# A change to a kernel

A Trainium2 kernel in Tile for eight cores. Each change is traced through the code before it is run; then its result is given, and at the end why.

## The inputs

From the reference program:

~~~python
kernel_name = 'mk_xattn_seq_d1_seqx_r4_661fa9'
~~~

The reference program's inputs, by name, type and shape, before any split over the cores:

~~~text
x: bfloat16 [32, 256, 256]
ctx_768: bfloat16 [32, 256, 192]
L0_xattn_Wq1: bfloat16 [256, 1024]
L0_xattn_Wk1: bfloat16 [256, 1024]
L0_xattn_Wv1: bfloat16 [256, 1024]
L0_xattn_Wo1: bfloat16 [1024, 256]
L0_xattn_bo1: bfloat16 [256]
L0_xattn_Wq2: bfloat16 [256, 1024]
L0_xattn_Wk2: bfloat16 [192, 1024]
L0_xattn_Wv2: bfloat16 [192, 1024]
L0_xattn_Wo2: bfloat16 [1024, 256]
L0_xattn_bo2: bfloat16 [256]
L0_xattn_Wp: bfloat16 [256, 2048]
L0_xattn_bp: bfloat16 [2048]
L0_xattn_W2: bfloat16 [1024, 256]
L0_xattn_b2: bfloat16 [256]
L0_xattn_g1: bfloat16 [256]
L0_xattn_be1: bfloat16 [256]
L0_xattn_g2: bfloat16 [256]
L0_xattn_be2: bfloat16 [256]
L0_xattn_g3: bfloat16 [256]
L0_xattn_be3: bfloat16 [256]
~~~

## The kernel

This version passes the check below.

~~~python
import concourse.bass as bass
from concourse import mybir
from concourse.libnrt import PhysicalAddress, get_dma_mask_from_physical, logical_to_physical_core_id
from concourse.masks import make_identity
ACT = mybir.ActivationFunctionType
ALU = mybir.AluOpType
F32 = mybir.dt.float32
BF = mybir.dt.bfloat16
NB = 4
H = 16
EPS = 1e-5
P = "L0_xattn_"
GROUPS = ((0, 1, 2), (3, 4, 5), (6, 7))
def input_shard_spec():
    c = ("core_a", "core_b", "hbm")
    return {"x": (c, None, None), "ctx_768": (c, None, None)}
def kernel(tc, ins, outs):
    nc = tc.nc
    out = outs[0]
    pe, act, dve, pool, sp = nc.tensor, nc.scalar, nc.vector, nc.gpsimd, nc.sync
    with (
        tc.sbuf_pool(name="const", bufs=1) as cp,
        tc.sbuf_pool(name="work", bufs=2) as wp,
        tc.sbuf_pool(name="att", bufs=2) as ap_,
    ):
        psum = {}
        with tc.block(name="main", schedule_with_timeline_sim=True):
            everyone = [list(range(8))]
            every = cp.tile([128, 8, NB, 512], BF, name="every")
            counts = cp.tile([128, 8], F32, name="counts")
            x_sb = cp.tile([128, NB, 2, 256], BF, name="x_sb")
            c_sb = cp.tile([128, NB, 2, 384], BF, name="c_sb")
            mine = x_sb
            def xload(b):
                sp.dma_start(out=x_sb[:, b], in_=ins["x"][b].rearrange("(t p) d -> p t d", p=128))
            def cload(b, eng=sp, c0=0):
                eng.dma_start(out=c_sb[:, b, :, c0:c0 + 192], in_=ins["ctx_768"][b].rearrange("(t p) d -> p t d", p=128))
            def wload(name, eng, kp=128, split=1, later=False):
                w = ins[P + name]
                K, N = w.shape
                t = cp.tile([kp, K // kp, N], BF, name="w_" + name)
                n = N // split
                def part(s):
                    eng.dma_start(out=t[:, :, s * n:(s + 1) * n],
                                  in_=w[:, s * n:(s + 1) * n].rearrange("(k p) n -> p k n", p=kp))
                if later:
                    return t, [lambda s=s: part(s) for s in range(split)]
                for s in range(split):
                    part(s)
                return t
            def halfload(name):
                w = ins[P + name]
                t = cp.tile([128, 3, w.shape[1]], BF, name="w_" + name)
                sp.dma_start(out=t[:, 0], in_=w[0:128])
                sp.dma_start(out=t[0:64, 1], in_=w[128:192])
                sp.dma_start(out=t[64:128, 1], in_=w[0:64])
                sp.dma_start(out=t[:, 2], in_=w[64:192])
                return t
            def colload(name, n, eng):
                t0 = cp.tile([128, n], BF, name="cb_" + name)
                with nc.allow_non_contiguous_dma(reason="tiny column vectors"):
                    eng.dma_start(out=t0[:], in_=ins[P + name][:].rearrange("(k p) -> p k", p=128))
                t = cp.tile([128, n], F32, name="cf_" + name)
                pool.tensor_copy(t[:], t0[:])
                return t
            def rowload(name, eng):
                t = cp.tile([128, 256], BF, name="rb_" + name)
                eng.dma_start(out=t[:], in_=ins[P + name][:].partition_broadcast(128))
                return t
            xload(0)
            cload(0, act)
            g1 = colload("g1", 2, sp)
            be1 = colload("be1", 2, act)
            ident = cp.tile([128, 128], BF, name="ident")
            zeros = wp.tile([128, 512], BF, name="zeros", tag="ge", bufs=3)
            dve.memset(zeros[:], 0.0)
            make_identity(nc, ident[:])
            mhalf = cp.tile([128, 2], F32, name="mhalf")
            dve.memset(mhalf[:], -0.5)
            Wk2a = ap_.tile([96, 2, 1024], BF, name="Wk2a", tag="kT2")
            sp.dma_start(out=Wk2a[:], in_=ins[P + "Wk2"].rearrange("(k p) n -> p k n", p=96))
            Wq1, q_halves = wload("Wq1", act, split=2, later=True)
            Wk1, k_halves = wload("Wk1", sp, split=2, later=True)
            for q_half, k_half in zip(q_halves, k_halves):
                q_half()
                k_half()
            Wv1 = wload("Wv1", act)
            xload(1)
            cload(0, c0=192)
            Wv2 = halfload("Wv2")
            Wo1 = wload("Wo1", sp)
            bo1 = rowload("bo1", sp)
            g2, be2 = colload("g2", 2, sp), colload("be2", 2, sp)
            Wq2 = wload("Wq2", sp)
            xload(2)
            cload(1)
            cload(1, c0=192)
            Wk2 = halfload("Wk2")
            bo2 = rowload("bo2", sp)
            Wo2 = wload("Wo2", sp)
            g3, be3 = colload("g3", 2, sp), colload("be3", 2, sp)
            xload(3)
            for b in (2, 3):
                cload(b)
                cload(b, c0=192)
            Wp = wload("Wp", sp)
            W2 = wload("W2", sp)
            bp = colload("bp", 16, sp)
            b2 = rowload("b2", sp)
            x1s = {}
            xb = cp.tile([128, NB, 2, 256], F32, name="xb")
            x2b = xb
            h3T = cp.tile([128, 2, NB * 256], BF, name="h3T")
            att_in, oTs = {}, {}
            rcs = cp.tile([128, NB, 2, 8, 4], F32, name="rcs")
            def evac(o, i, who):
                if who[0] == "a":
                    act.copy(o, i)
                else:
                    dve.tensor_copy(o, i)
            with tc.psum_pool(name="ps", bufs=1) as ps, tc.manual_schedule(engines={mybir.EngineType.PE}):
                def fill(dt=F32):
                    return psum["fill"](dt)
                psum["fill"] = lambda dt: ps.tile([128, 512 if dt == F32 else 1024], dt, name="f", tag="f", bufs=4)
                psum["s"] = lambda: ps.tile([128, 2, 2, 256], F32, name="s", tag="s", bufs=2)
                def ln_stats(src, eng=dve, half=False):
                    mv = wp.tile([128, 2, 2], F32, name="mv", bufs=4)
                    for t in range(2):
                        st = wp.tile([128, 6], F32, name="st", bufs=4)
                        dve.bn_stats(st[:], src[:, t])
                        dve.bn_aggr(mv[:, t], st[:])
                    ve = wp.tile([128, 2], F32, name="ve", bufs=4)
                    quick = dve if eng is dve else pool
                    rs = wp.tile([128, 2], F32, name="rs", bufs=4)
                    quick.tensor_scalar_add(ve[:], mv[:, :, 1], EPS)
                    pool.tensor_tensor(rs[:], ve[:], mhalf[:], ALU.pow)
                    h = wp.tile([128, 2, 256], BF, name="h", bufs=5)
                    for t in range(2):
                        e = dve if half and t == 0 else eng
                        e.tensor_scalar(h[:, t], src[:, t], mv[:, t, 0:1], rs[:, t:t + 1], ALU.subtract, ALU.mult)
                    return h
                def ln_T(h, g, be, hT, col0):
                    pt = fill(BF)
                    for k in range(2):
                        for t in range(2):
                            c0 = k * 256 + t * 128
                            pe.transpose(pt[:, c0:c0 + 128], h[:, t, k * 128:(k + 1) * 128], ident[:])
                    for k in range(2):
                        dve.tensor_scalar(hT[:, k, col0:col0 + 256], pt[:, k * 256:(k + 1) * 256],
                                          g[:, k:k + 1], be[:, k:k + 1], ALU.mult, ALU.add)
                def projT(W, rhs, dst):
                    def one(j, who):
                        pt = fill()
                        for m in range(2):
                            mm = 2 * j + m
                            for k in range(2):
                                pe.matmul(pt[:, m * 256:(m + 1) * 256], W[:, k, mm * 128:(mm + 1) * 128], rhs[:, k],
                                          start=(k == 0), stop=(k == 1))
                        evac(dst[:, 2 * j:2 * j + 2].rearrange("p a b -> p (a b)"), pt[:], who)
                    return [(0.525, lambda who, j=j: one(j, who)) for j in range(4)]
                def projV(W, lhs, dst):
                    def one(t, half, who):
                        pt = fill()
                        for k in range(2):
                            pe.matmul(pt[:], lhs[:, k, t * 128:(t + 1) * 128], W[:, k, half * 512:(half + 1) * 512],
                                      start=(k == 0), stop=(k == 1))
                        evac(dst[:, t, half * 8:half * 8 + 8, 0:64], pt[:].rearrange("p (h d) -> p h d", d=64), who)
                    return [(0.525, lambda who, t=t, half=half: one(t, half, who)) for half in range(2) for t in range(2)]
                def pair():
                    return [fill() for g in range(2)]
                def halves(W, s, g):
                    return W[64 * g:64 * g + 64, s]
                def evac2(outs, pts, who):
                    for o, pt, e in zip(outs, pts, who):
                        evac(o, pt, e)
                def projT2(W, cT, dst):
                    def one(j, who):
                        pts = pair()
                        for m in range(2):
                            for s in range(3):
                                for g in range(2):
                                    mm = 4 * j + 2 * g + m
                                    pe.matmul(pts[g][:, m * 256:(m + 1) * 256], halves(W, s, g)[:, mm * 128:(mm + 1) * 128],
                                              halves(cT, s, g), start=(s == 0), stop=(s == 2))
                        evac2([dst[:, 4 * j + 2 * g:4 * j + 2 * g + 2].rearrange("p a b -> p (a b)") for g in range(2)],
                              [pt[:] for pt in pts], who)
                    return [(0.79, lambda who, j=j: one(j, who)) for j in range(2)]
                def projV2(W, cT, dst):
                    def one(half, who):
                        pts = pair()
                        for s in range(3):
                            for g in range(2):
                                pe.matmul(pts[g][:], halves(cT, s, g)[:, g * 128:(g + 1) * 128],
                                          halves(W, s, g)[:, half * 512:(half + 1) * 512], start=(s == 0), stop=(s == 2))
                        evac2([dst[:, g, half * 8:half * 8 + 8, 0:64] for g in range(2)],
                              [pt[:].rearrange("p (h d) -> p h d", d=64) for pt in pts], who)
                    return [(0.79, lambda who, half=half: one(half, who)) for half in range(2)]
                def ctx_T(c, cT):
                    pt = fill(BF)
                    for t in range(2):
                        for s in range(3):
                            c0 = s * 256 + t * 128
                            pe.transpose(pt[:, c0:c0 + 128], c[:, t, s * 128:(s + 1) * 128], ident[:])
                    dve.tensor_copy(cT[:].rearrange("p a b -> p (a b)"), pt[:, 0:768])
                def newV(name):
                    V = ap_.tile([128, 2, H, 65], BF, name=name)
                    pool.memset(V[:, :, :, 64:65], 1.0)
                    return V
                hA = {}
                def normalize_x(b):
                    hA[b] = ln_stats(x_sb[:, b], pool if b else dve, b == 1)
                    for t in range(2):
                        pool.tensor_tensor(xb[:, b, t], x_sb[:, b, t], bo1[:], ALU.add)
                def stA(b):
                    h = hA.pop(b)
                    hT = wp.tile([128, 2, 256], BF, name="hT")
                    qT = ap_.tile([128, 8, 256], BF, name="qT")
                    kT = ap_.tile([128, 8, 256], BF, name="kT")
                    V = newV("V")
                    att_in[b, 1] = (qT, kT, V)
                    qs, ks, vs = projT(Wq1, hT, qT), projT(Wk1, hT, kT), projV(Wv1, hT, V)
                    return [(0.26, lambda who: ln_T(h, g1, be1, hT, 0))] + qs + ks + vs
                def stK0():
                    cT = wp.tile([96, 2, 256], BF, name="cT")
                    qT = ap_.tile([128, 8, 256], BF, name="qT2")
                    kT = ap_.tile([128, 8, 256], BF, name="kT2")
                    V = newV("V2")
                    att_in[0, 2] = (qT, kT, V)
                    def ct(who):
                        pt = fill(BF)
                        for t in range(2):
                            for k in range(2):
                                c0 = k * 256 + t * 128
                                pe.transpose(pt[0:96, c0:c0 + 128], c_sb[:, 0, t, k * 96:(k + 1) * 96], ident[:])
                        dve.tensor_copy(cT[:].rearrange("p a b -> p (a b)"), pt[0:96, 0:512])
                    return [(0.26, ct)] + projT(Wk2a, cT, kT)
                def stKV2(b):
                    cT = wp.tile([128, 3, 256], BF, name="cT3", tag="cT")
                    if b:
                        qT = ap_.tile([128, 8, 256], BF, name="qT2")
                        kT = ap_.tile([128, 8, 256], BF, name="kT2")
                        att_in[b, 2] = (qT, kT, newV("V2"))
                    qT, kT, V = att_in[b, 2]
                    return [(0.4, lambda who: ctx_T(c_sb[:, b], cT))] + projT2(Wk2, cT, kT) + projV2(Wv2, cT, V)
                def oproj(oT, Wo, qt, resid, dst):
                    pt = fill()
                    for c in range(8):
                        pe.matmul(pt[:, 0:256], oT[:, c, qt * 128:(qt + 1) * 128], Wo[:, c], start=(c == 0), stop=(c == 7))
                    dve.tensor_tensor(dst[:, qt], pt[:, 0:256], resid[:, qt], ALU.add)
                def stO1(b, hs):
                    x1 = wp.tile([128, 2, 256], F32, name="x1", bufs=3)
                    def o(qt):
                        oproj(oTs[b, 1], Wo1, qt, xb[:, b], x1)
                        if qt == 1:
                            hs["h"] = ln_stats(x1, pool if b else dve)
                            x1b = wp.tile([128, 2, 256], F32, name="x1b", bufs=3)
                            for t in range(2):
                                pool.tensor_tensor(x1b[:, t], x1[:, t], bo2[:], ALU.add)
                            x1s[b] = x1b
                    return [(1.05, lambda who: o(0)), (1.05, lambda who: o(1))]
                def stQ2(b, hs):
                    h2T = wp.tile([128, 2, 256], BF, name="h2T")
                    return [(0.26, lambda who: ln_T(hs["h"], g2, be2, h2T, 0))] + projT(Wq2, h2T, att_in[b, 2][0])
                def stO2(b, hs):
                    x2 = wp.tile([128, 2, 256], F32, name="x2")
                    def stats():
                        hs["h"] = ln_stats(x2, pool if b < 2 else dve)
                        for t in range(2):
                            pool.tensor_tensor(x2b[:, b, t], x2[:, t], b2[:], ALU.add)
                    def o(qt):
                        oproj(oTs[b, 2], Wo2, qt, x1s[b], x2)
                        if qt == 1 and b != 2:
                            stats()
                    hs["stats"] = stats
                    return [(1.05, lambda who: o(0)), (1.05, lambda who: o(1)),
                            (0.26, lambda who: ln_T(hs["h"], g3, be3, h3T, b * 256))]
                def du_S(b, layer, j, between):
                    qT, kT, V = att_in[b, layer]
                    Es = []
                    for i in range(2):
                        S = ps.tile([128, 2, 2, 256], F32, name="s", tag="s", bufs=2)
                        p = 2 * j + i
                        for kt in range(2):
                            for h in range(2):
                                pe.matmul(S[:, h, kt], kT[64 * h:64 * h + 64, p, kt * 128:(kt + 1) * 128],
                                          qT[64 * h:64 * h + 64, p], start=True, stop=True)
                        E = ap_.tile([128, 2, 2, 256], BF, name="E", bufs=4)
                        act.activation(E[:].rearrange("p h k q -> p (h k q)"), S[:].rearrange("p h k q -> p (h k q)"),
                                       ACT.Exp, scale=0.125)
                        Es.append(E)
                        if i == 0:
                            between()
                    return Es
                def du_PV(b, layer, p, E):
                    V = att_in[b, layer][2]
                    pv = ps.tile([128, 512], F32, name="pv", tag="f", bufs=4)
                    for qt in range(2):
                        for h in range(2):
                            c0 = (2 * qt + h) * 65
                            for kt in range(2):
                                pe.matmul(pv[:, c0:c0 + 65], E[:, h, kt, qt * 128:(qt + 1) * 128], V[:, kt, 2 * p + h],
                                          start=(kt == 0), stop=(kt == 1))
                    v3 = pv[:, 0:260].rearrange("p (a d) -> p a d", d=65)
                    rc = rcs[:, b, layer - 1, p]
                    dve.reciprocal(rc, v3[:, :, 64])
                    o = ap_.tile([128, 2, 128], BF, name="o", bufs=4)
                    dve.tensor_tensor(o[:].rearrange("p q (h d) -> p (q h) d", d=64), v3[:, :, 0:64],
                                      rc.unsqueeze(2).broadcast_to([128, 4, 64]), ALU.mult)
                    return o
                def du_T_halves(units):
                    tts = [fill(BF), fill(BF)]
                    for i, (b, layer, p, o) in enumerate(units):
                        for qt in range(2):
                            for g in range(2):
                                r = slice(64 * g, 64 * g + 64)
                                pe.transpose(tts[g][:, (2 * i + qt) * 64:(2 * i + qt) * 64 + 64], o[r, qt], ident[r, r])
                    b, layer, p, _ = units[0]
                    if p == 0:
                        oTs[b, layer] = ap_.tile([128, 8, 256], BF, name="oT", bufs=3)
                    o4 = oTs[b, layer][:, p:p + 2].rearrange("p a (t g r) -> p g (a t) r", g=2, r=64)
                    for g in range(2):
                        dve.tensor_copy(o4[:, g], tts[g][:, 0:256].rearrange("p (a r) -> p a r", r=64))
                def du_T(units):
                    tt = fill(BF)
                    for i, (b, layer, p, o) in enumerate(units):
                        for qt in range(2):
                            pe.transpose(tt[:, i * 256 + qt * 128:i * 256 + (qt + 1) * 128], o[:, qt], ident[:])
                    b, layer, p, _ = units[0]
                    if p == 0:
                        oTs[b, layer] = ap_.tile([128, 8, 256], BF, name="oT", bufs=3)
                    dve.tensor_copy(oTs[b, layer][:, p:p + 2].rearrange("p a b -> p (a b)"), tt[:, 0:512])
                load = {"a": 0.0, "v": 0.0}
                def run(item, who=None):
                    cost, f, kind = item
                    if kind == "k":
                        load["a"] += 0.48
                        load["v"] += 0.6
                        f("va")
                        return
                    if kind != "e":
                        f("v")
                        load["v"] += {"t": 0.7, "c": 0.9, "o": 1.2}[kind]
                        return
                    who = who or min("av", key=lambda e: load[e] - (0.6 if e == "a" else 0))
                    load[who] += 0.48 if who == "a" else 0.6
                    f(who)
                SLOTS = [(0, 1), (1, 1), (0, 2), (2, 1), (3, 1), (1, 2), (2, 2), (3, 2)]
                start = {k: 4 * i for i, k in enumerate(SLOTS)}
                todo = []
                def add(release, deadline, units, kind, get):
                    todo.append([release, deadline, len(todo), units, kind, get])
                issued = {}
                lazy, hs3 = {}, {}
                def part(key, make, i):
                    def get():
                        if key not in lazy:
                            lazy[key] = make()
                        return lazy[key][i]
                    get.key, get.first = key, i == 0
                    return get
                def proj_deadlines(s):
                    return [s - 1.6, s - 0.6, s + 0.4, s + 1.4], [s, s, s + 2, s + 2]
                for b in range(NB):
                    s1, s2 = start[b, 1], start[b, 2]
                    mk = lambda b=b: stA(b)
                    r1 = start[b - 2, 1] + 5 if b >= 2 else -9
                    dk, dv = proj_deadlines(s1)
                    add(r1 - 1, s1 - 2 if b else -5, 0.5, "t", part(("A", b), mk, 0))
                    for j in range(4):
                        first = b == 0 and j == 0
                        add(r1, -3 if first else dk[j], 1, "e", part(("A", b), mk, 1 + j))
                        add(r1, -2.8 if first else dk[j], 1, "e", part(("A", b), mk, 5 + j))
                        add(r1, dv[j], 1, "e", part(("A", b), mk, 9 + j))
                    mk = lambda b=b: stKV2(b)
                    r2 = start[b - 2, 2] + 5 if b >= 2 else -9
                    if b == 0:
                        mk0 = lambda: stK0()
                        add(-9, -6, 0.5, "c", part(("K0", 0), mk0, 0))
                        for j in range(4):
                            add(-9, (-4, -2.5, -2.4, s2 + 1.4)[j], 1, "e", part(("K0", 0), mk0, 1 + j))
                    add(r2 - 1 if b else 5, s2 - 3, 0.8, "c", part(("K", b), mk, 0))
                    for j in range(2):
                        if b:
                            add(r2, s2 + (-1, 1)[j], 1.5, "k", part(("K", b), mk, 1 + j))
                        add(r2, s2 + (0, 2)[j], 1.5, "k", part(("K", b), mk, 3 + j))
                    hs = {}
                    mo = lambda b=b, hs=hs: stO1(b, hs)
                    mq = lambda b=b, hs=hs, kv=part(("K" if b else "K0", b), lambda b=b: stKV2(b) if b else stK0(), 0): kv() and stQ2(b, hs)
                    add(s1 + 5, max(s1 + 5, s2 - 6), 2, "o", part(("O", b), mo, 0))
                    add(s1 + 5, max(s1 + 5, s2 - 6), 2, "o", part(("O", b), mo, 1))
                    add(s1 + 6, max(s1 + 6, s2 - 3), 0.5, "t", part(("Q", b), mq, 0))
                    for j in range(4):
                        add(s1 + 7, s2 + j - 2.6, 1, "e", part(("Q", b), mq, 1 + j))
                    hs = hs3[b] = {}
                    mp = lambda b=b, hs=hs: stO2(b, hs)
                    add(s2 + 5, (s2 + 6 if b else 20), 2, "o", part(("P", b), mp, 0))
                    add(s2 + 5, (s2 + 7 if b else 21), 2, "o", part(("P", b), mp, 1))
                    add(s2 + 8, s2 + 10, 0.5, "t", part(("P", b), mp, 2))
                order = {"A": 0, "K": 0, "Q": 0, "O": 0, "P": 0}
                now = [-9]
                def settled(t, i):
                    key = ("O" if t[5].key[0] == "Q" else "P", t[5].key[1])
                    return t[4] != "t" or t[5].key[0] == "A" or (
                        not any(u[4] == "o" and u[5].key == key for u in todo) and issued.get(key, 99) <= i - (1 if t[5].key == ("Q", 0) else 2))
                def pick(i, budget):
                    got = []
                    while True:
                        paired = any(t[4] == "k" for t in got)
                        ready = sorted((t for t in todo if t[0] <= i and (t[4] not in "ek" or t[5].key in issued) and settled(t, i)
                                        and not (paired and t[4] == "k")
                                        and not (t[1] > i and t[4] in "tck" and any(u[4] in "tck" for u in got))), key=lambda t: (t[1], t[2]))
                        if not ready or (ready[0][1] > i and sum(t[3] for t in got) + ready[0][3] > budget + 0.3):
                            break
                        todo.remove(ready[0])
                        got.append(ready[0])
                        if ready[0][4] == "o":
                            issued[ready[0][5].key] = i
                    return got
                def fills_for(i, last):
                    units = sum(t[3] for t in todo if t[0] <= last)
                    got = pick(i, units / (last + 1 - i))
                    rank = {"k": 3, "e": 0, "o": 1, "c": 2, "t": 2}
                    got.sort(key=lambda t: rank[t[4]])
                    return [(t[3], t[5], t[4]) for t in got]
                def issue(t, who=None):
                    cost, get, kind = t
                    issued[get.key] = now[0]
                    run((cost, get()[1], kind), who)
                pend = {}
                def du(spec, fills):
                    fills = list(fills)
                    for e in load:
                        load[e] = max(0.0, load[e] - 3.9)
                    pairs = [f for f in fills if f[2] == "k"]
                    fills = [f for f in fills if f[2] != "k"]
                    def between():
                        for f in pairs:
                            issue(f)
                    Es = du_S(*spec, between) if spec else None
                    if Es:
                        load["a"] += 1.85
                    first = [f for f in fills if f[2] == "e"]
                    def one(who):
                        if first:
                            f = first.pop(0)
                            fills.remove(f)
                            issue(f, who)
                        elif any(f[2] == "g" for f in fills):
                            f = next(f for f in fills if f[2] == "g")
                            fills.remove(f)
                            f[1]()
                    if "T" in pend:
                        (du_T if pairs or not Es else du_T_halves)(pend.pop("T"))
                        load["v"] += 0.35
                    one("v")
                    prev = pend.pop("E", None)
                    Ts = []
                    if prev:
                        pb, pl, pj, pE = prev
                        for k in range(2):
                            Ts.append((pb, pl, 2 * pj + k, du_PV(pb, pl, 2 * pj + k, pE[k])))
                            load["v"] += 0.45
                    for f in fills:
                        if f[2] == "g":
                            f[1]()
                        else:
                            issue(f)
                    if Ts:
                        pend["T"] = Ts
                    if Es:
                        pend["E"] = (*spec, Es)
                warm = fill()
                for _ in range(9):
                    pe.matmul(warm[:], zeros[:, 0:128], zeros[:], start=True, stop=True)
                normalize_x(0)
                stA0 = part(("A", 0), lambda: stA(0), 0)
                stA0()
                pre = sorted((t for t in todo if t[1] < -1.7), key=lambda t: (t[1], t[2]))
                for t in pre:
                    todo.remove(t)
                    issue((t[3], t[5], t[4]))
                n_du = 4 * len(SLOTS)
                for i, (b, layer) in enumerate(SLOTS):
                    for j in range(4):
                        now[0] = 4 * i + j
                        if now[0] in (1, 4, 7):
                            normalize_x((1, 4, 7).index(now[0]) + 1)
                            load["v"] += 0.8
                        ff = fills_for(4 * i + j, n_du - 1)
                        print('DU', 4*i+j, [(f[1].key, f[2]) for f in ff])
                        du((b, layer, j), ff)
                def geglu(fT, t0, n, lo, ms=range(8), between=()):
                    rhs = [h3T[:, k, t0:t0 + n] for k in range(2)]
                    for m in ms:
                        pg, pa = psum["s"]()[:, 0].rearrange("p k q -> p (k q)"), psum["fill"](F32)
                        for half, pt in ((1, pg), (0, pa)):
                            mm = m + 8 * half
                            for k in range(2):
                                pe.matmul(pt[:, 0:n], Wp[:, k, mm * 128:(mm + 1) * 128], rhs[k],
                                          start=(k == 0), stop=(k == 1))
                        ge = wp.tile([128, 512], BF, name="ge", bufs=3)
                        act.activation(ge[:, 0:n], pg[:, 0:n], ACT.Gelu, bias=bp[:, 8 + m:9 + m])
                        dve.scalar_tensor_tensor(fT[m // 4][:, m % 4, lo:lo + n], pa[:, 0:n], bp[:, m:m + 1], ge[:, 0:n], ALU.add, ALU.mult)
                        for f in between[m:m + 1]:
                            f()
                def down(b, fT, lo, tiles=(0, 1)):
                    py = []
                    def step(i):
                        if i == 0:
                            py.append(psum["fill"](F32))
                        pt, n = py[0], len(tiles)
                        for k in range(i * n, i * n + n):
                            t, c = tiles[k // 8], k % 8
                            pe.matmul(pt[:, t * 256:t * 256 + 256], fT[c // 4][:, c % 4, lo + t * 128:lo + t * 128 + 128], W2[:, c],
                                      start=(c == 0), stop=(c == 7))
                        if i == 7:
                            w = slice(tiles[0] * 256, tiles[-1] * 256 + 256)
                            dve.tensor_tensor(mine[:, b].rearrange("p t d -> p (t d)")[:, w], pt[:, w],
                                              x2b[:, b].rearrange("p t d -> p (t d)")[:, w], ALU.add)
                    return [lambda i=i: step(i) for i in range(8)]
                def run_all(steps):
                    for f in steps:
                        f()
                def by_two(steps):
                    return [lambda i=i: run_all(steps[i:i + 2]) for i in range(0, len(steps), 2)]
                def newf():
                    return [ap_.tile([128, 4, 512], BF, name="f" + tag, tag=tag) for tag in ("qT", "kT")]
                def rest_of_geglu(fT, ln=None):
                    run_all(down(0, fT, 0))
                    d = by_two(down(1, fT, 256, (0,)) + down(1, fT, 256, (1,)))
                    geglu(fT, 512, 256, 0, range(4), d)
                    if ln:
                        ln("v")
                    geglu(fT, 512, 256, 0, range(4, 8), d)
                    geglu(fT, 768, 128, 256, range(8), by_two(down(2, fT, 0, (0,)) + down(2, fT, 0, (1,))))
                    geglu(fT, 896, 128, 384, range(8), by_two(down(3, fT, 256, (0,))))
                    run_all(down(3, fT, 256, (1,)))
                fT = newf()
                gq = [(2, lambda m=m: geglu(fT, 0, 512, 0, m), "g") for m in ((0, 1), (2, 3), (4, 5), (6, 7))]
                left = {b: [t[5]()[1] for t in sorted(todo, key=lambda t: t[2]) if t[5].key[1] == b] for b in range(NB)}
                for b in range(NB - 1):
                    for f in left[b][:-1]:
                        f("v")
                du(None, gq[:1])
                gq[1][1]()
                du_T(pend.pop("T"))
                hs3[2]["stats"]()
                gq[2][1]()
                for f in left[3][:2]:
                    f("v")
                ok = wp.tile([128, 512], BF, name="ge", bufs=3)[:, 0:256]
                cnt = wp.tile([128, 1], F32, name="cnt", bufs=1)
                ones = cp.tile([128, 1], F32, name="ones")
                flag = wp.tile([1, 1], mybir.dt.int32, name="flag", bufs=1)
                rflat = rcs[:].rearrange("p a b c d -> p (a b c d)")
                pool.memset(ones[:], 1.0)
                dve.tensor_scalar(ok, rflat, 1e-20, None, ALU.is_ge)
                dve.scalar_tensor_tensor(ok, rflat, 1e20, ok, ALU.is_le, ALU.mult, accum_out=cnt[:])
                with tc.collective(replica_groups=everyone, shared_outs=[counts[:]], sems=1) as c1:
                    c1.remote_dma_broadcast_einops(counts[:].unsqueeze(2), cnt[:], remote_sem=c1.sems[0], repeat="R p f -> S p R f")
                    c1.wait_inc(c1.sems[0], 16, acquire=[counts[:]])
                    gq[3][1]()
                    for b in range(NB - 1):
                        for f in left[b][-1:]:
                            f("v")
                    pf = fill()
                    total = wp.tile([1, 1], F32, name="total", bufs=1)
                    rest_of_geglu(fT, left[3][2])
                    pe.matmul(pf[0:1, 0:8], ones[:], counts[:], start=True, stop=True)
                    dve.reduce_sum(total[:], pf[0:1, 0:8], axis=mybir.AxisListType.X)
                    dve.tensor_copy(flag[:], total[:])
        PIECES = [(0, 0, 512), (1, 0, 512), (2, 0, 256), (2, 256, 512), (3, 0, 256), (3, 256, 512)]
        def store(b, lo, hi, first):
            o4 = out.rearrange("(r b) (t p) d -> b t p r d", b=NB, p=128)
            for t in range(lo // 256, hi // 256):
                sp.dma_start(out=o4[b, t][:, first:], in_=every[:, first:, b, t * 256:(t + 1) * 256])
        def gather(cc):
            for arm in tc.SwitchCoreId([mybir.EngineType.Pool, mybir.EngineType.SP]):
                r = arm.logical % 8
                phys = [logical_to_physical_core_id(arm.logical - r + q, arm.node_id_4) for q in range(8)]
                to = PhysicalAddress.from_phys(phys[0], node_id=arm.node_id_4)
                masks = [get_dma_mask_from_physical(q, to.phys) for q in phys]
                if r == 0:
                    cc.wait_entry_barrier(synchronizes=[every[:]])
                own = out.rearrange("(r b) (t p) d -> r b p t d", b=NB, p=128)[0]
                both, t0, t1 = slice(0, 2), slice(0, 1), slice(1, 2)
                own_tiles = {(0, 0): [both], (1, 0): [both], (2, 0): [t0], (2, 256): [t1], (3, 0): [t0, t1]}
                for sem, (b, lo, hi) in zip(cc.sems, PIECES):
                    if r:
                        cc.remote_dma(every[:, r, b, lo:hi], mine[:, b].rearrange("p t d -> p (t d)")[:, lo:hi],
                                      remote_sem=sem, pid=to.pnc, routing_id=to.rid, dma_engine_mask=masks[r])
                    else:
                        for t in own_tiles.get((b, lo), ()):
                            sp.dma_start(out=own[b][:, t], in_=mine[:, b, t])
                        cc.wait_inc(sem, sum(m.bit_count() for m in masks[1:]), acquire=[every[:, 1:, b, lo:hi]])
                        store(b, lo, hi, 1)
        def safe_attention(hq, Wq, qT, kT, V, keys):
            for c, f in projT(Wq, hq, qT) + keys:
                f("vv")
            oT = ap_.tile([128, 8, 256], BF, name="oT", bufs=3)
            for p in range(8):
                for qt in range(2):
                    o = ap_.tile([128, 2, 128], BF, name="o", bufs=4)
                    for h in range(2):
                        r = slice(64 * h, 64 * h + 64)
                        S = psum["s"]()[:, 0].rearrange("p k q -> p (k q)")
                        pe.matmul(S[:, 0:256], qT[r, p, qt * 128:(qt + 1) * 128], kT[r, p], start=True, stop=True)
                        nm = wp.tile([128, 2], F32, name="nm", bufs=2)
                        dve.reduce_max(nm[:, 0:1], S[:, 0:256], axis=mybir.AxisListType.X)
                        dve.tensor_scalar(nm[:, 1:2], nm[:, 0:1], -0.125, None, ALU.mult)
                        E = ap_.tile([128, 2, 2, 256], BF, name="E", bufs=4)
                        e, eT = E[:, 0, 0], E[:, 0, 1]
                        act.activation(e, S[:, 0:256], ACT.Exp, scale=0.125, bias=nm[:, 1:2])
                        pt = fill(BF)
                        for kt in range(2):
                            pe.transpose(pt[:, kt * 128:(kt + 1) * 128], e[:, kt * 128:(kt + 1) * 128], ident[:])
                        dve.tensor_copy(eT, pt[:, 0:256])
                        pv = fill()
                        for kt in range(2):
                            pe.matmul(pv[:, 0:65], eT[:, kt * 128:(kt + 1) * 128], V[:, kt, 2 * p + h],
                                      start=(kt == 0), stop=(kt == 1))
                        rc = wp.tile([128, 2], F32, name="rc", bufs=2)
                        dve.reciprocal(rc[:, 0:1], pv[:, 64:65])
                        dve.tensor_scalar(o[:, 0, 64 * h:64 * h + 64], pv[:, 0:64], rc[:, 0:1], None, ALU.mult)
                    pt = fill(BF)
                    pe.transpose(pt[:, 0:128], o[:, 0], ident[:])
                    dve.tensor_copy(oT[:, p, qt * 128:(qt + 1) * 128], pt[:, 0:128])
            return oT
        def safe_batch(b):
            xf = wp.tile([128, 2, 256], BF, name="h", bufs=5)
            cf = c_sb[:, 0]
            sp.dma_start(out=xf[:], in_=ins["x"][bass.ds(b, 1)].rearrange("o (t p) d -> p (o t) d", p=128))
            for c0 in (0, 192):
                sp.dma_start(out=cf[:, :, c0:c0 + 192], in_=ins["ctx_768"][bass.ds(b, 1)].rearrange("o (t p) d -> p (o t) d", p=128))
            qT = ap_.tile([128, 8, 256], BF, name="qT")
            kT = ap_.tile([128, 8, 256], BF, name="kT")
            hT = wp.tile([128, 2, 256], BF, name="hT")
            ln_T(ln_stats(xf), g1, be1, hT, 0)
            V = newV("V")
            oT = safe_attention(hT, Wq1, qT, kT, V, projT(Wk1, hT, kT) + projV(Wv1, hT, V))
            x1 = wp.tile([128, 2, 256], F32, name="x1", bufs=3)
            xr = wp.tile([128, 2, 256], F32, name="x1b", bufs=3)
            for t in range(2):
                dve.tensor_tensor(xr[:, t], xf[:, t], bo1[:], ALU.add)
                oproj(oT, Wo1, t, xr, x1)
            hT = wp.tile([128, 2, 256], BF, name="hT")
            ln_T(ln_stats(x1), g2, be2, hT, 0)
            cT = wp.tile([128, 3, 256], BF, name="cT")
            ctx_T(cf, cT)
            V = newV("V")
            oT = safe_attention(hT, Wq2, qT, kT, V, projT2(Wk2, cT, kT) + projV2(Wv2, cT, V))
            x2 = wp.tile([128, 2, 256], F32, name="x2")
            xr = wp.tile([128, 2, 256], F32, name="x1b", bufs=3)
            for t in range(2):
                dve.tensor_tensor(xr[:, t], x1[:, t], bo2[:], ALU.add)
                oproj(oT, Wo2, t, xr, x2)
            hT = wp.tile([128, 2, 256], BF, name="hT")
            ln_T(ln_stats(x2), g3, be3, hT, 0)
            dve.tensor_copy(h3T[:, :, bass.ds(b * 256, 256)], hT[:])
            xr = wp.tile([128, 2, 256], F32, name="x1b", bufs=3)
            for t in range(2):
                dve.tensor_tensor(xr[:, t], x2[:, t], b2[:], ALU.add)
            dve.tensor_copy(x2b[:, bass.ds(b, 1)].rearrange("p o a b -> p (o a) b"), xr[:])
        with tc.collective(replica_groups=everyone, shared_outs=[every[:]], sems=len(PIECES)) as cc:
            gather(cc)
        good = nc.values_load(flag[0:1, 0:1], min_val=0, max_val=262144,
                              skip_runtime_bounds_check_because="a count of at most 262144 table entries")
        with tc.If(good != 262144), tc.psum_pool(name="ps3", bufs=1) as ps:
            psum["s"] = lambda: ps.tile([128, 2, 2, 256], F32, name="s", tag="s", bufs=2)
            psum["fill"] = lambda dt: ps.tile([128, 512 if dt == F32 else 1024], dt, name="f", tag="f", bufs=4)
            with tc.For_i(0, NB, 1) as b:
                safe_batch(b)
            fT = newf()
            geglu(fT, 0, 512, 0)
            rest_of_geglu(fT)
            with tc.collective(replica_groups=everyone, shared_outs=[every[:]], sems=1, stream="retry") as c2:
                inc = c2.remote_dma_broadcast_einops(
                    every[:].rearrange("p r b f -> p r (b f)"), mine[:].rearrange("p b t d -> p (b t d)"),
                    remote_sem=c2.sems[0], repeat="R p f -> S p R f")
                c2.wait_inc(c2.sems[0], inc, acquire=[every[:]])
            for b in range(NB):
                store(b, 0, 512, 0)
~~~

## The check

Each version is built for the chip and then run in the instruction-level simulator with its race detector on. The run must end, and the outputs must be finite and agree with the reference within bounds. A version can fail by a data race, a semaphore race, a deadlock, NaN or inf, wrong values, a read of memory that it has not written, or a refusal by the build. The simulator fills memory that was never written with NaN and refuses most reads of bytes that still belong to an earlier tile. Tile gives a tile its slot at its first write; tiles of one tag take their slots in the order in which the code first writes them, while other ready work may be reordered; a deadlock over slots is found when the kernel is built. The race detector takes semaphore waits and drains, with what follows from them, as order. Queue order serves between TensorE's matmuls and transposes, except in the row-tile case below; on another engine it does not order a compute instruction's write after an earlier compute instruction's read, whatever the distance. It also counts as data races, when nothing orders them, two engines on one PSUM bank and 32-partition quadrant, reads included; two matmuls from different row tiles of one tiling mode into one bank and quadrant; and two Pool instructions in which different Q7 cores both read or both write the same 16 partitions, the cores being counted from each operand's start partition. A wait on an engine's compute instruction covers its earlier compute instructions. Most reads of SBUF or PSUM bytes last written under another tensor's name are refused, padding included.

## Change 1, to the kernel above

~~~diff
--- before.py
+++ after.py
@@ -344,7 +344,7 @@
                     who = who or min("av", key=lambda e: load[e] - (0.6 if e == "a" else 0))
                     load[who] += 0.48 if who == "a" else 0.6
                     f(who)
-                SLOTS = [(0, 1), (1, 1), (0, 2), (2, 1), (3, 1), (1, 2), (2, 2), (3, 2)]
+                SLOTS = [(0, 1), (1, 1), (0, 2), (2, 1), (1, 2), (3, 1), (2, 2), (3, 2)]
                 start = {k: 4 * i for i, k in enumerate(SLOTS)}
                 todo = []
                 def add(release, deadline, units, kind, get):
@@ -393,9 +393,9 @@
                         add(s1 + 7, s2 + j - 2.6, 1, "e", part(("Q", b), mq, 1 + j))
                     hs = hs3[b] = {}
                     mp = lambda b=b, hs=hs: stO2(b, hs)
-                    add(s2 + 5, (s2 + 6 if b else 20), 2, "o", part(("P", b), mp, 0))
-                    add(s2 + 5, (s2 + 7 if b else 21), 2, "o", part(("P", b), mp, 1))
-                    add(s2 + 8, s2 + 10, 0.5, "t", part(("P", b), mp, 2))
+                    add(s2 + 5, (s2 + 12), 2, "o", part(("P", b), mp, 0))
+                    add(s2 + 5, (s2 + 13), 2, "o", part(("P", b), mp, 1))
+                    add(s2 + 8, min(s2 + 15, 31), 0.5, "t", part(("P", b), mp, 2))
                 order = {"A": 0, "K": 0, "Q": 0, "O": 0, "P": 0}
                 now = [-9]
                 def settled(t, i):
~~~

### Trace

1. The diff by hunk.
 - Hunk 1: `SLOTS` puts (1,2) before (3,1). `start[1,2]` goes from 20 to 16 and `start[3,1]` from 16 to 20. This moves releases and deadlines of A3, K1, K3, O1, O3, Q1, Q3 and P1, and the order in which `oT` (bufs=3) and the `h`, `x1`, `qT2`, `kT2` and `V2` tiles are used.
 - Hunk 2: the deadlines of P's two "o" items become s2+12 and s2+13, and that of its "t" item min(s2+15, 31). Releases stay.

2. `oT` ring. Do eight tiles still find a free one of three slots? First writes come at start+2, in `du_T` or `du_T_halves`.
 - The 4th, (2,1) at 14, needs (0,1), read by O0 at 5.
 - The 6th, (3,1) at 22, needs a free slot: (2,1) is read by O2 with release 17 and deadline 18, and (0,2) by P0 with deadlines 20 and 21.
 - The 7th, (2,2) at 26, can take the other of these two slots.
 - The 8th, (3,2) at 30, can take the slot of (3,1), read by O3 with deadline 25; (1,2) is read by P1 with deadlines 28 and 29.

 `pick` always takes a ready item whose deadline is ≤ i, so each reader precedes the write in PE order. Closed.

3. P items left over. P2's "o" items are released at 29 with deadlines 36 and 37. At i=31 the budget is `units / (last + 1 - i)` = units/1, which covers them, so they go by 31. P2's "t" is released at 32 and stays in `left[2]`. P1's "t" has deadline 31, and P1's "o" items go by 29, so it is settled by 31. Closed.

4. `x1b` and `h` rings. The 4th `x1b` (O3, from 25) needs P0's reads, done by 21. The 10th `h` comes at 21 or later and needs a free slot: that of A3's, whose "t" has deadline 18, can serve. Closed.

5. `qT2`, `kT2`, `V2` for b=3: r2 = start[1,2]+5 = 21, so K3's "c" is released at 20. The last PV of (1,2) is in DU 20, and in `du` a "c" fill is issued after PV. Closed.

6. Q for each batch. `du` runs `Es = du_S(*spec, between)` before any fill except "k" pairs. DU s2 reads `qT[..., p]` with p = 0, 1, which is chunk j=0 of `projT(Wq2, ...)`. Is chunk 0 therefore issued by DU s2−1?
 - b=1: s1=4, s2=16. O1 goes by 10, Q1's "t" is settled by 12, and its "e" items have deadlines from 13.4. In time.
 - b=2: s1=12, s2=24. O2 goes by 18, the "t" is settled by 20, with deadline 21; the "e" deadlines start at 21.4. In time.
 - b=0: s1=0, s2=8. O0 is released at 5 with deadline 5. `settled` has the exception `1 if t[5].key == ("Q", 0) else 2`, so "t" goes at 6, "e" at 7, and the scores at 8. In time by one DU.
 - b=3: now s1=20, s2=28, the same gap of 8, without that exception.

7. b=3 by hand. O3's "o" items have release 25 and deadline max(25, 22) = 25, so both are picked at 25 and `issued[("O", 3)]` is 25. Q3's "t" has release 26, but `settled` asks `issued.get(key, 99) <= i - 2`, so 25 ≤ 24 fails at 26 and 25 ≤ 25 holds at 27. It is picked at 27.

8. Can Q3's "e" join it at 27? Its release is s1+7 = 27 and its deadline 25.4. `pick` also demands `t[5].key in issued` for "e" kinds. ("Q", 3) enters `issued` only in `issue`, when DU 27's fills run, after `pick` has returned; inside `pick` only "o" kinds set it. So the first "e" is picked for DU 28.

9. DU 28 is (3, 2, 0). Its `du_S` issues `pe.matmul(S[:, h, kt], kT[...], qT[64 * h:64 * h + 64, p], ...)` for p = 0 and 1 first; `between()` issues only "k" fills. The "e" fill that evacuates into `att_in[3, 2][0]` chunk 0 follows in the code. `stKV2(3)` only calls `ap_.tile` for `qT2`, and no other line writes it. PE order is manual, and a dependency tracked from program order cannot make this read wait for a later write. Formerly s1=16 put O3 at 21 to 22 and "t" by 25, well ahead of 28.

10. The score matmul thus reads a `qT2` tile with no write before it. The bytes of its ring slot, if it gets one, belong to batch 1's `qT2`. How the builder treats a tile read before its first write is not in the printed lines; a refusal or a stuck build remains possible.

11. Ranking: the read in DU 28 is certain on every schedule, since the Python issue order fixes it, and the other places close. The forecast is a read of unwritten or another tile's memory, with a build-time stop as the lesser alternative.

Verdict before the run: it reads memory that it has not written, or goes out of bounds (chance of passing: 4 in 100).

### Result

The version read memory that it had not written, or went out of bounds.

~~~text
concourse.bass_interp.WorkerFailure: Worker process crashed during simulation: 1 (exit code 1), 2 (exit code 1), 3 (exit code 1), 4 (exit code 1), 5 (exit code 1), 6 (exit code 1), 7 (exit code 1), 8 (exit code 1)
Worker 1 raised RuntimeError: Attempt to read data for sbuf tensor qT2_2260 (id: 248) accessed memory that's potentially conflicting with
- qT2_1311 (line 240, id: 160)
(The other workers' errors are in this exception's `raised`, and on stderr.)
~~~

## Trying a fix

Steps 7 to 9 found it: DU 28 reads `qT2_2260`, by its place batch 3's `qT2`, before its first write, while the bytes still belong to `qT2_1311`, likely batch 1's, two tiles earlier in the ring. `settled` needs batch 0's one-DU exception for `("Q", 3)` too.

~~~diff
--- before.py
+++ after.py
@@ -402,5 +402,5 @@
                     key = ("O" if t[5].key[0] == "Q" else "P", t[5].key[1])
                     return t[4] != "t" or t[5].key[0] == "A" or (
-                        not any(u[4] == "o" and u[5].key == key for u in todo) and issued.get(key, 99) <= i - (1 if t[5].key == ("Q", 0) else 2))
+                        not any(u[4] == "o" and u[5].key == key for u in todo) and issued.get(key, 99) <= i - (1 if t[5].key in (("Q", 0), ("Q", 3)) else 2))
                 def pick(i, budget):
                     got = []
~~~

O3 at 25 lets Q3's "t" go at 26. At 27 the "e" items with deadlines 25.4 and 26.4 are picked, so chunks 0 and 1 precede DU 28; chunks 2 and 3 follow in DUs 28 and 29, before their reads in 30 and 31. Batch 0 already uses this spacing. K3, V2 and the `oT` ring keep their order by count. The remaining risk is a fault after DU 28 that the crash hid, or a slot stall in the changed fill order. Chance of passing: 88 in 100.

The patched version passed the check.

The run confirms that Q3's chunks reach `qT2` before the score matmuls read them, and that no later fault stops this version; it was not run on a chip. The patch cures the fault: it moves real writes ahead of the reads and keeps the new `SLOTS` and the P deadlines. It gives up one DU of distance between O3 and the transposes of its normalised rows. Issuing Q3's first "e" before DU 28's `du_S` is another place, untested.

## Why change 1 failed

The rule comes from the code and the message: the bytes of a tile that a score matmul reads must be written, in code order, before that read. PE order is manual here, so an "e" fill issued after `du_S` cannot serve that DU's scores. Before the change `start[3, 1]` was 16, twelve DUs ahead of `start[3, 2]`, which left room for the two-DU delay of `settled`. A chip would be harmed too: by the code's order these scores use old bytes, not batch 3's queries.

The trace in hindsight. The forecast was right, and steps 7 to 9 decided it. Step 10 left open how the builder treats a tile read before its first write; the result settles that this version built and that the simulator refused the read. Step 10's owner of the slot, "batch 1's `qT2`", fits the message, which names an earlier `qT2` tile but not its batch. The patched version passed with only the settling delay of Q3 shortened, which agrees with step 6's account of batch 0's exception.

To carry over. When a change reorders the slots of a hand-made schedule like this one, walk each producer chain with its release, settling delay and issue conditions, and check that every part of a tile that a unit reads is written, in code order, before that read is issued, counting the order inside the unit as well.
